# A change to a kernel

A Trainium2 kernel in raw Bass. Each change is traced through the code before it is run; then its result is given, and at the end why.

## The inputs

The reference program's inputs, by name, type and shape:

~~~text
L0_attn_x: bfloat16 [1, 2048, 256]
L0_attn_Wq: bfloat16 [256, 256]
L0_attn_bq: bfloat16 [256]
L0_attn_Wk: bfloat16 [256, 64]
L0_attn_bk: bfloat16 [64]
L0_attn_Wv: bfloat16 [256, 64]
L0_attn_bv: bfloat16 [64]
L0_attn_Wo: bfloat16 [256, 256]
L0_ffn_gate_w: float32 [8, 256]
L0_ffn_w_gate: float32 [8, 256, 176]
L0_ffn_w_up: float32 [8, 256, 176]
L0_ffn_w_down: float32 [8, 176, 256]
L0_ffn_sw_gate: float32 [256, 704]
L0_ffn_sw_up: float32 [256, 704]
L0_ffn_sw_down: float32 [704, 256]
L0_ffn_shared_gate_w: float32 [256, 1]
~~~

## The kernel

This version passes the check below. Parts that the changes do not touch are left out, as marked.

~~~python
from contextlib import ExitStack
import numpy as np
import concourse.bass as bass
from concourse import mybir
P = 128
T = 2048
HID = 256
HEADS, KV_HEADS, D = 16, 4, 16
GROUP = HEADS // KV_HEADS
E, TOP, I, IS = 8, 2, 176, 704
ROPE_BASE = 1000000.0
SCALE = float(D) ** -0.5
KT = HID // P
NT = T // P
BLK = 512
NB = T // BLK
TPB = BLK // P
HALF = 2
TURNS = KV_HEADS // HALF
ROW = 32
EPT = P // E
ET = I // EPT
ST = -(-IS // P)
FT = ET + ST
SUB = 256
CHUNKS = T // SUB
CPB = CHUNKS // TURNS
LOGITS = E + 1
NEG = -3.0e38
M_BANKS, E_BANKS, GU_BANKS = 2, 2, 2
P_RING = 8
FFN_BIAS, SCORE_BIAS, SCORE_FIRST, FFN_LATE = 5000.0, 2000.0, 300.0, 1000.0
QTE_RING = 4
F_RING = 3
PIECE = 1088
NEG_ROW = D
ALU = mybir.AluOpType
ACT = mybir.ActivationFunctionType
F32, F32R, BF16 = mybir.dt.float32, mybir.dt.float32r, mybir.dt.bfloat16
AX = mybir.AxisListType
BLOCKS = [(0, qb) for qb in range(NB)] + [(1, qb) for qb in reversed(range(NB))]
def width(i, kb):
    return min(BLK, (i + 1) * P - kb * BLK)
def key_tiles(b):
    return TPB * (BLOCKS[b][1] + 1)
def first_query(b, j):
    return max(0, (j - TPB * BLOCKS[b][1]) * P)
def on_diagonal(b, j):
    return j >= TPB * BLOCKS[b][1]
def plan_body():
    steps = []
    clock = {"pe": 0.0, "dve": 0.0, "act": 0.0, "pool": 0.0}
    done = {}
    handover = {"pe": 460.0, "dve": 380.0, "act": 420.0, "pool": 380.0}
    def length(step):
        kind = step[0]
        if kind in ("score", "max"):
            w = width(step[2], step[3])
            diag = P if step[3] == BLOCKS[step[1]][1] else 0
            return w + diag if kind == "score" else 160 + 2.5 * w
        if kind in ("escore", "exp"):
            w = BLK - first_query(step[1], step[2])
            return w if kind == "escore" else 120 + 2.0 * w
        if kind == "values":
            return 150 + BLK - first_query(step[1], step[2])
        return {"negate": 1100, "causal": 1500, "turn_max": 512, "join": 820, "out": 1150, "turn_out": 1040,
                "divide": 2400, "gate_up": 2090, "tanh": 640, "silu": 810, "weigh": 1650, "hidden": 810,
                "high": 740, "low": 1650, "down": 1570, "chunk_out": 1150}[kind]
    maxima, probs = [], []
    for b, (_, qb) in enumerate(BLOCKS):
        for i in range(TPB * qb, TPB * (qb + 1)):
            maxima += [("score", b, i, kb, h) for kb in range(qb + 1) for h in range(GROUP)]
        for j in range(key_tiles(b)):
            probs += [("escore", b, j, h) for h in range(GROUP)]
    tiles = [(c, t) for c in range(CPB) for t in range(FT)]
    blocks = range(len(BLOCKS))
    streams = {
        "score": ("pe", maxima), "turn_max": ("pe", [("turn_max", b) for b in blocks]),
        "escore": ("pe", probs), "values": ("pe", [("values", b, j) for b in blocks for j in range(key_tiles(b))]),
        "causal": ("pool", [("causal", b, j) for b in blocks for j in range(key_tiles(b)) if on_diagonal(b, j)]),
        "turn_out": ("pe", [("turn_out", b) for b in blocks]),
        "exp": ("act", [("exp", *s[1:]) for s in probs]), "out": ("act", [("out", b) for b in blocks]),
        "gate_up": ("pe", [("gate_up", *s) for s in tiles]), "tanh": ("act", [("tanh", *s) for s in tiles]),
        "silu": ("dve", [("silu", *s) for s in tiles]), "weigh": ("pool", [("weigh", *s) for s in tiles]),
        "hidden": ("dve", [("hidden", *s) for s in tiles]), "high": ("act", [("high", *s) for s in tiles]),
        "low": ("pool", [("low", *s) for s in tiles]), "down": ("pe", [("down", *s) for s in tiles]),
        "chunk_out": ("act", [("chunk_out", c) for c in range(CPB)]),
    }
    at = {kind: 0 for kind in streams}
    slots = []
    slots_done = [0.0, 0.0]
    emptied = 0
    pe_attention = pe_ffn = 0.0
    pe_done = {"score": 0.0, "escore": 0.0}
    pe_all = {kind: sum(length(s) for s in streams[kind][1]) for kind in pe_done}
    sums = [sum(length(s) for kind in kinds for s in streams[kind][1])
            for kinds in (("score", "turn_max", "escore", "values", "turn_out"), ("gate_up", "down"))]
    def needs(kind, n, step):
        def of(other, m):
            return [streams[other][1][m]] if m >= 0 else []
        if kind == "turn_max":
            return [("negate", step[1])] + of("out", step[1] - QTE_RING)
        if kind == "score":
            return of("turn_max", step[1] - 2)
        if kind == "escore":
            return of("exp", n - E_BANKS) + ([("join", step[1])] if step[2] == 0 else [])
        if kind == "exp":
            return of("escore", n) + of("values", n // GROUP - P_RING // GROUP)
        if kind == "values":
            return of("exp", GROUP * n + GROUP - 1) + ([("causal", *step[1:])] if on_diagonal(*step[1:]) else []) + (of("out", step[1] - 1) if step[2] == 0 else [])
        if kind == "out":
            return [("values", step[1], key_tiles(step[1]) - 1)] + ([("divide", step[1] - 1)] if step[1] else [])
        if kind == "causal":
            return [("exp", *step[1:], GROUP - 1)]
        if kind == "turn_out":
            return of("out", n)
        if kind == "chunk_out":
            return [("down", step[1], FT - 1)]
        return {"gate_up": lambda: of("hidden", n - GU_BANKS), "tanh": lambda: of("gate_up", n),
                "silu": lambda: of("tanh", n), "weigh": lambda: of("silu", n),
                "hidden": lambda: of("weigh", n) + of("low", n - 2),
                "high": lambda: of("hidden", n) + of("down", n - F_RING), "low": lambda: of("high", n),
                "down": lambda: of("low", n) + (of("chunk_out", step[1] - 1) if step[2] == 0 else [])}[kind]()
    while True:
        best = None
        for kind, (engine, queue) in streams.items():
            n = at[kind]
            if n == len(queue):
                continue
            step = queue[n]
            need = needs(kind, n, step)
            if any(d not in done for d in need):
                continue
            ready = max([done[d] for d in need], default=0.0)
            if kind in ("score", "turn_max", "turn_out"):
                if len(slots) - emptied >= M_BANKS:
                    continue
                ready = max(ready, slots_done[len(slots)])
            start = max(clock[engine], ready)
            order = start
            if kind in ("gate_up", "down"):
                order += FFN_BIAS * (pe_ffn / sums[1] - pe_attention / sums[0]) + FFN_LATE
            if kind == "score":
                order += SCORE_BIAS * (pe_done["score"] / pe_all["score"] - pe_done["escore"] / pe_all["escore"]) - SCORE_FIRST
            if best is None or order < best[0]:
                best = (order, start, kind, engine, step, False)
        if emptied < len(slots):
            step = slots[emptied]
            source = {"max": "score", "join": "turn_max", "divide": "turn_out"}[step[0]]
            start = max(clock["dve"], done[(source, *step[1:])])
            if best is None or start < best[0]:
                best = (start, start, step[0], "dve", step, True)
        if best is None:
            return steps
        _, start, kind, engine, step, from_slot = best
        steps.append(step)
        clock[engine] = start + length(step)
        done[step] = clock[engine] + handover[engine]
        if from_slot:
            emptied += 1
            slots_done.append(done[step])
            if kind == "max" and step[2:] == (TPB * (BLOCKS[step[1]][1] + 1) - 1, BLOCKS[step[1]][1], GROUP - 1):
                step = ("negate", step[1])
                steps.append(step)
                clock[engine] += length(step)
                done[step] = clock[engine] + handover[engine]
        else:
            at[kind] += 1
            if kind in ("score", "turn_max", "turn_out"):
                slots.append(({"score": "max", "turn_max": "join", "turn_out": "divide"}[kind], *step[1:]))
            if kind in pe_done:
                pe_done[kind] += length(step)
            if kind in ("gate_up", "down"):
                pe_ffn += length(step)
            elif engine == "pe":
                pe_attention += length(step)
def build(nc, a, out):
    steps = plan_body()
    n_units = sum(s[0] == "score" for s in steps)
    n_blocks = len(BLOCKS)
    n_exps = sum(s[0] == "exp" for s in steps)
    n_values = n_exps // GROUP
    n_tiles = CPB * FT
    n_causal = n_blocks * TPB
    m_slots = n_units + 2 * n_blocks
    scr_q = nc.dram_tensor("scr_q", (HEADS * D // P, P, T), BF16, kind="Internal").ap()
    scr_k = nc.dram_tensor("scr_k", (KV_HEADS, D, T), BF16, kind="Internal").ap()
    scr_y = nc.dram_tensor("scr_y", (CHUNKS, P, SUB // P, HID), F32, kind="Internal").ap()
    scr_x = nc.dram_tensor("scr_x", (CHUNKS, P, KT, SUB), F32, kind="Internal").ap()
    scr_e = nc.dram_tensor("scr_e", (CHUNKS, SUB // P, P, P), F32, kind="Internal").ap()
    scr_g = nc.dram_tensor("scr_g", (CHUNKS, SUB), F32, kind="Internal").ap()
    with ExitStack() as ctx:
        def sb(name, shape, dt):
            return ctx.enter_context(nc.sbuf_tensor(name, shape, dt))
        def sem(name):
            return ctx.enter_context(nc.semaphore(name))
        ps_m = ctx.enter_context(nc.psum_tensor("ps_m", [P, M_BANKS, BLK], F32))
        ps_e = ctx.enter_context(nc.psum_tensor("ps_e", [P, E_BANKS, BLK], F32))
        ps_gu = ctx.enter_context(nc.psum_tensor("ps_gu", [P, GU_BANKS, 2, SUB], F32))
        ps_o = ctx.enter_context(nc.psum_tensor("ps_o", [P, BLK], F32))
        ps_d = ctx.enter_context(nc.psum_tensor("ps_d", [P, SUB // P, HID], F32))
        w_gu = [sb(f"w_gu{n}", [P, KT, 2, FT, P], F32R) for n in range(2)]
        w_dn = [sb(f"w_dn{n}", [P, FT, HID], F32R) for n in range(2)]
# ... lines 204 to 207 left out
        x_c = sb("x_c", [P, 2, KT, SUB], F32R)
# ... lines 209 to 217 left out
        SPLITS = 3
        room = sb("room", [P, SPLITS * PIECE], F32)
        work = room[:, 0:12 * SUB].rearrange("p (n a b) -> p n a b", n=6, a=2)
        tanh, act_g, act_c, h_sb = (work[:, n, :, :] for n in range(4))
        y_buf = work[:, 4:6, :, :].rearrange("p n a b -> p n (a b)")
        h_hi = sb("h_hi", [P, F_RING, SUB], F32R)
        h_lo = sb("h_lo", [P, F_RING, SUB], F32R)
# ... lines 225 to 255 left out
        gate = sb("gate", [P, 2, NT], F32)
# ... lines 257 to 270 left out
        n_pieces = n_gu + FT * HID // PIECE
# ... lines 272 to 287 left out
        s_hi, s_lo = sem("s_hi"), sem("s_lo")
# ... lines 289 to 301 left out
        gu_full = sem("gu_full")
        t_ok, a_ok, ac_ok, h_ok = sem("t_ok"), sem("a_ok"), sem("ac_ok"), sem("h_ok")
        hi_ok, lo_ok = sem("hi_ok"), sem("lo_ok")
        dn_done = sem("dn_done")
        d_copied = sem("d_copied")
# ... lines 307 to 317 left out
        flat_src = [a["wgu"].rearrange("p k g t n -> p (k g t n)"), a["wdn"].rearrange("p t n -> p (t n)")]
        def piece(gate_up, down, n):
            if n < n_gu:
                return gate_up[:, n * PIECE:(n + 1) * PIECE]
            return down[:, (n - n_gu) * PIECE:(n - n_gu + 1) * PIECE]
        def raw(n):
            return places[n] if n < 2 * SPLITS else places[n % SPLITS]
        def part(which, n):
            return piece(gu_flat[which], dn_flat[which], n)
        KINDS = 3
        GROUPS = [slice(0, TPB), slice(TPB, NT)]
        ROOT_AT = 1
        block = ctx.enter_context(nc.Block())
        def load_group(sp, half, turn):
            for h in range(GROUP):
                src = scr_q[bass.ds(turn, 1), half * 64 + h * D:half * 64 + (h + 1) * D, :]
                sp.dma_start(q_st[ROW * h:ROW * h + D, half, :], src.rearrange("o p t -> (o p) t"))\
                    .then_inc(st_q[half], 16)
                src = scr_k[bass.ds(turn * HALF + half, 1), :, :]
                sp.dma_start(k_z[ROW * h:ROW * h + D, half, h, :], src.rearrange("o p t -> (o p) t"))\
                    .then_inc(st_q[half], 16)
            sp.dma_start(v_st[:, half, :, :],
                         v_all[:, :, bass.ds(turn * HALF + half, 1), :].rearrange("p n o c -> p n (o c)"))\
                .then_inc(st_q[half], 16)
        ST_Q = 16 * (2 * GROUP + 1)
        def load_input(sp, c, chunk):
            sp.dma_start(x_c[:, c % 2, :, :].bitcast(F32), scr_x[bass.ds(chunk, 1)].rearrange("o p k t -> (o p) k t"))\
                .then_inc(st_x[c % 2], 16)
        def load_weights(sp, c, chunk):
            sp.dma_start(c_c[:, c % 2, 0, :].rearrange("p (i t) -> p i t", t=P),
                         scr_e[bass.ds(chunk, 1)].rearrange("o i p t -> p (o i) t")).then_inc(st_c[c % 2], 16)
            sp.dma_start(c_c[:, c % 2, 1, :], scr_g[bass.ds(chunk, 1), :].broadcast_to([P, SUB]))\
                .then_inc(st_c[c % 2], 16)
        ST_C = 16 * 2
        @block.sync
        def _(sp):
            sp.dma_start(x_in[:, 0:TPB, :], x_tiles[:, 0:TPB, :]).then_inc(s_x[0], 16)
            sp.dma_start(ident[:, :], a["ident"]).then_inc(s_id, 16)
            sp.dma_start(w_tmp[:, 0:KT * 4 * P + KT * 3 * 64], a["wqkv"]).then_inc(s_wqk, 16)
            sp.dma_start(bias_q[:, :, :], a["bq"]).then_inc(s_wqk, 16)
            sp.dma_start(bias_k[:, :], a["bk"]).then_inc(s_wqk, 16)
# ... lines 359 to 388 left out
            for h in range(GROUP):
                sp.dma_start(k_z[ROW * h + NEG_ROW:ROW * h + NEG_ROW + 2, 0, h, :], a["ones"]).then_inc(s_ones, 16)
            sp.wait_ge(s_v, NB)
            for n in range(KINDS):
                sp.wait_ge(s_qsaved[n], 16 * NB)
            sp.wait_ge(s_ones, 16 * GROUP)
            load_group(sp, 0, 0)
            sp.wait_ge(s_xsaved, 16 * CHUNKS)
            sp.wait_ge(s_rt, NB)
            for c in range(2):
                load_input(sp, c, c)
# ... lines 400 to 410 left out
            with sp.Fori(0, TURNS) as turn:
# ... lines 412 to 417 left out
                for step in steps:
                    if step[0] == "weigh" and step[2] == FT - 1:
                        c = step[1]
                        sp.wait_ge(ac_ok, turn * n_tiles + (c + 1) * FT)
                        sp.sem_inc(sp_waited, 1)
                        chunk = this_chunk + c + 2 if c < CPB - 2 else other_chunk + (c + 2 - CPB)
                        load_input(sp, c, chunk)
                        load_weights(sp, c, chunk)
                    if step[0] == "chunk_out":
                        c = step[1]
                        sp.wait_ge(d_copied, turn * CPB + c + 1 + 1)
                        sp.sem_inc(sp_waited, 1)
                        sp.dma_start(scr_y[bass.ds(this_chunk + c, 1)].rearrange("o p t c -> (o p) (t c)"),
                                     y_buf[:, c % 2, :]).then_inc(y_saved, 16)
                        sp.wait_ge(y_saved, turn * (16 * CPB) + 16 * (c + 1))
                        sp.sem_inc(y_free, 1)
                    if step == ("divide", NB - 1):
                        sp.wait_ge(on_ok, turn * n_blocks + NB + 1)
                        sp.sem_inc(sp_waited, 1)
                        load_group(sp, 0, other)
            sp.wait_ge(st_q[0], ST_Q * (TURNS + 1))
            sp.dma_start(x_ep, x_tiles).then_inc(ep_x, 16)
            for n in range(CHUNKS - 2):
                if n == 4:
                    sp.wait_ge(h_ok, TURNS * n_tiles + GU_BANKS)
                sp.dma_start(y_ep[n], scr_y[n]).then_inc(ep_y[n], 16)
            for n in range(NT // 2):
# ... lines 445 to 452 left out
        def _(pool):
# ... lines 454 to 458 left out
            for n in range(n_pieces):
                pool.wait_ge(s_hi, n + 1)
                nc.gpsimd.tensor_tensor(part(1, n), raw(n), part(0, n).bitcast(F32),
                                        ALU.subtract).then_inc(s_lo, 1)
                pool.wait_ge(s_lo, n + 1)
                following = n + 2 * SPLITS if n < SPLITS else n + SPLITS
                if n < SPLITS or 2 * SPLITS <= n < n_pieces - SPLITS:
                    pool.dma_start(raw(n), piece(*flat_src, following)).then_inc(s_raw[following], 16)
                if n == 2 * SPLITS - 1:
                    nc.gpsimd.memset(k_z[:, 0, :, :].rearrange("p h t -> p (h t)").bitcast(F32), 0.0)\
                        .then_inc(s_zero, 1)
            pool.wait_ge(s_rt, NB)
            nc.gpsimd.memset(k_z[:, 1, :, :].rearrange("p h t -> p (h t)").bitcast(F32), 0.0).then_inc(s_zero, 1)
            with pool.Fori(0, TURNS) as turn:
                n_w = n_l = 0
                for step in steps:
# ... lines 475 to 485 left out
                    if step[0] == "weigh":
                        _, c, t = step
                        if t == 0:
                            pool.wait_ge(st_c[c % 2], turn * (ST_C * CPB // 2) + ST_C * (c // 2 + 1))
                        pool.wait_ge(a_ok, turn * n_tiles + n_w + 1)
                        nc.gpsimd.tensor_tensor(act_c[:, n_w % 2, :], act_g[:, n_w % 2, :],
                                                c_c[:, c % 2, 0 if t < ET else 1, :], ALU.mult).then_inc(ac_ok, 1)
                        n_w += 1
                    if step[0] == "low":
# ... lines 495 to 500 left out
        def _(act):
            def root(group):
                tiles = GROUPS[group]
                act.wait_ge(s_var, group + 1)
                nc.scalar.activation(std_b[:, tiles], var_b[:, tiles], ACT.Sqrt).then_inc(s_std, 1)
            def split(n):
                act.wait_ge(s_raw[n], 16)
                nc.scalar.copy(part(0, n), raw(n)).then_inc(s_hi, 1)
            root(0)
            for b in range(NB):
                for n in range(KINDS):
                    rows = 64 if n == 2 else P
                    for rot in range(2):
# ... lines 514 to 516 left out
                        if b:
                            act.wait_ge(s_qsaved[n], 16 * b)
                        act.activation(qk_ev[0:rows, n, rot, :], ps_banks[m % 4][0:rows, :],
                                       ACT.Identity, bias=bias).then_inc(s_qkev, 1)
                    if b == 0 and n == ROOT_AT:
                        root(1)
                if b:
                    act.wait_ge(s_xsaved, 32 * b)
                    act.wait_ge(s_rt, b)
                for c in range(BLK // SUB):
                    lo = b * BLK + c * SUB
                    nc.scalar.copy(x_c[:, c, :, :], x_t[:, :, lo:lo + SUB]).then_inc(s_xr, 1)
                if b < NB - 1:
                    for n in range(SPLITS * b, SPLITS * (b + 1)):
                        split(n)
            act.wait_ge(s_lg, 1)
            nc.scalar.activation(pr[:, :, :], pr[:, :, :], ACT.Exp).then_inc(s_pr, 1)
            nc.scalar.activation(gate[:, 0, :], lg[:, :, E], ACT.Tanh, scale=0.5).then_inc(s_pr, 1)
            for n in range(SPLITS * (NB - 1), n_pieces):
                split(n)
            act.nop().then_inc(e_exp, E_BANKS)
            act.nop().then_inc(o_copied, QTE_RING)
            act.nop().then_inc(d_copied, 1)
            with act.Fori(0, TURNS) as turn:
                n_x = n_g = n_h = 0
                for step in steps:
                    if step[0] == "exp":
                        _, b, j, h = step
                        off = first_query(b, j)
                        act.wait_ge(e_full, turn * n_exps + n_x + 1)
                        act.wait_ge(pv_done, turn * n_values + n_x // GROUP + 1)
                        nc.scalar.activation(prob[:, n_x % P_RING, off:], ps_e[:, n_x % E_BANKS, off:],
                                             ACT.Exp, scale=SCALE).then_inc(e_exp, 1)
                        n_x += 1
                    if step[0] == "out":
                        b = step[1]
                        values_so_far = sum(key_tiles(n) for n in range(b + 1))
                        act.wait_ge(pv_done, turn * n_values + values_so_far + P_RING // GROUP)
                        act.wait_ge(on_ok, turn * n_blocks + b + 1)
                        nc.scalar.copy(o_sb[:, :], ps_o[:, :]).then_inc(o_copied, 1)
                    if step[0] == "tanh":
                        act.wait_ge(gu_full, turn * n_tiles + n_g + 1)
                        nc.scalar.activation(tanh[:, n_g % 2, :], ps_gu[:, n_g % GU_BANKS, 0, :], ACT.Tanh,
                                             scale=0.5).then_inc(t_ok, 1)
                        n_g += 1
                    if step[0] == "high":
                        act.wait_ge(h_ok, turn * n_tiles + n_h + GU_BANKS + 1)
                        act.wait_ge(dn_done, turn * n_tiles + n_h + 1)
                        nc.scalar.copy(h_hi[:, n_h % F_RING, :], h_sb[:, n_h % 2, :]).then_inc(hi_ok, 1)
                        n_h += 1
                    if step[0] == "chunk_out":
                        c = step[1]
                        act.wait_ge(dn_done, turn * n_tiles + (c + 1) * FT + F_RING)
                        act.wait_ge(y_free, turn * CPB + c + 1)
                        nc.scalar.copy(y_buf[:, c % 2, :],
                                       ps_d[:, :, :].rearrange("p a b -> p (a b)")).then_inc(d_copied, 1)
            for n in range(1, NB, 2):
                act.wait_ge(ep_tp, n + 1)
                for k in range(KT):
                    last = nc.scalar.copy(o_t[k][:, n * BLK:(n + 1) * BLK], turned[n % 2][:, k, :])
                last.then_inc(ep_t[n], 1)
            for n in range(NT // 2):
                act.wait_ge(ep_p, n + 1)
                nc.scalar.copy(at_b[:, 2 * n:2 * n + 2, :],
                               ps_gu[:, n % GU_BANKS, :, :]).then_inc(ep_b, 1)
        @block.vector
        def _(dve):
            chain = [0]
            def link(ins):
                chain[0] += 1
                ins.then_inc(s_dve, 1)
                dve.wait_ge(s_dve, chain[0])
            def statistics(group):
# ... lines 590 to 600 left out
                nc.vector.tensor_copy(mean_f[:, tiles], mean_b[:, tiles])
                nc.vector.tensor_scalar(var_b[:, tiles], var_b[:, tiles], 1e-5, None, ALU.add).then_inc(s_var, 1)
            def roots(group):
                tiles = GROUPS[group]
                dve.wait_ge(s_std, group + 1)
                dve.wait_ge(s_var, group + 1)
                link(nc.vector.reciprocal(rstd[:, tiles], std_b[:, tiles]))
            def norm(b):
                tiles = range(TPB * b, TPB * (b + 1))
                for n in tiles:
                    last = nc.vector.tensor_scalar(x_in[:, n, :], x_in[:, n, :], mean_f[:, n:n + 1], None,
                                                   ALU.subtract)
                link(last)
                for n in tiles:
                    last = nc.vector.tensor_scalar(x_in[:, n, :], x_in[:, n, :], rstd[:, n:n + 1], None, ALU.mult)
                last.then_inc(s_xn, 1)
            def store_xt(b):
                dve.wait_ge(s_xtp, b + 1)
                nc.vector.tensor_copy(x_t[:, :, b * BLK:(b + 1) * BLK],
                                      ps_d[:, :, :].rearrange("p a b -> p (a b)").bitcast(BF16)
                                      .rearrange("p (k t) -> p k t", k=KT)).then_inc(s_xt, 1)
            def rope(b):
                dve.wait_ge(s_tab[b % 2], 16 * (b // 2 + 1))
                for n in range(KINDS):
                    rows = 64 if n == 2 else P
                    dve.wait_ge(s_qkev, (b * KINDS + n) * 2 + 2)
                    for rot in range(2):
                        last = nc.vector.tensor_tensor(qk_ev[0:rows, n, rot, :], qk_ev[0:rows, n, rot, :],
                                                       cos_sin[0:rows, rot, (b % 2) * BLK:(b % 2 + 1) * BLK], ALU.mult)
                    link(last)
                    nc.vector.tensor_tensor(qk_ev[0:rows, n, 0, :], qk_ev[0:rows, n, 0, :], qk_ev[0:rows, n, 1, :],
                                            ALU.add).then_inc(s_rope, 1)
            def values(b):
                dve.wait_ge(s_vp, b + 1)
                bias = bias_v[:, :].rearrange("p (g d) -> p g d", d=D)
                for i in range(TPB):
                    last = nc.vector.tensor_tensor(v_all[:, TPB * b + i, :, 0:D],
                                                   ps_o[:, i * 64:(i + 1) * 64].rearrange("p (g d) -> p g d", d=D),
                                                   bias, ALU.add)
                last.then_inc(s_v, 1)
# ... lines 641 to 651 left out
            for b in range(NB):
# ... lines 653 to 656 left out
                if b + 1 < NB:
                    store_xt(b + 1)
            dve.wait_ge(s_rt, NB)
            dve.wait_ge(s_const, 64)
            logit_ps = ps_e[:, 0, 0:NT * 2 * LOGITS].rearrange("p (n s l) -> p n s l", n=NT, s=2)
            def per_token(ap):
                return ap.unsqueeze(2).broadcast_to([P, NT, E])
# ... lines 664 to 672 left out
            def per_expert(ap):
                return ap.unsqueeze(1).broadcast_to([P, NT, E])
# ... lines 675 to 694 left out
            nc.vector.tensor_tensor(pr[:, :, :], pr[:, :, :], per_token(st16[:, 1, :]), ALU.mult).then_inc(s_cx, 1)
            nc.vector.tensor_scalar(gate[:, 1, :], gate[:, 0, :], 1.0, 0.25, ALU.add, ALU.mult).then_inc(s_cx, 1)
            dve.wait_ge(s_ct, 1)
            nc.vector.tensor_copy(c_t[:, 0, :], ps_d[:, 0, 0:P]).then_inc(s_cc, 1)
            nc.vector.tensor_copy(c_t[0:NT, 1, :], ps_d[0:NT, 0, P:2 * P]).then_inc(s_cc, 1)
            nc.vector.engine_nop().then_inc(m_free, M_BANKS)
            nc.vector.engine_nop().then_inc(h_ok, GU_BANKS)
            nc.vector.engine_nop().then_inc(on_ok, 1)
            nc.vector.engine_nop().then_inc(lo_ok, 2)
            nc.vector.engine_nop().then_inc(y_free, 2)
            with dve.Fori(0, TURNS) as turn:
                n_m = n_g = n_h = 0
                chained = [0]
                def own(ins):
                    chained[0] += 1
                    ins.then_inc(mx_ok, 1)
                    dve.wait_ge(mx_ok, turn * (2 * n_blocks) + chained[0])
                for step in steps:
                    if step[0] == "max":
                        _, b, i, kb, h = step
                        dve.wait_ge(m_full, turn * m_slots + n_m + 1)
                        nc.vector.tensor_reduce(mx[:, i % TPB, h, kb:kb + 1], ps_m[:, n_m % M_BANKS, 0:width(i, kb)],
                                                AX.X, ALU.max).then_inc(m_free, 1)
                        n_m += 1
                    if step[0] == "negate":
                        b = step[1]
                        dve.wait_ge(m_free, turn * m_slots + n_m + M_BANKS)
                        own(nc.vector.tensor_reduce(negc[:, :, :], mx[:, :, :, 0:BLOCKS[b][1] + 1], AX.X, ALU.max,
                                                    negate=True))
# ... lines 724 to 727 left out
                    if step[0] == "join":
                        b = step[1]
                        half, qb = BLOCKS[b]
                        dve.wait_ge(m_full, turn * m_slots + n_m + 1)
                        dve.wait_ge(o_copied, turn * n_blocks + b + 1)
                        bank = ps_m[:, n_m % M_BANKS, :].bitcast(BF16)[:, 0:BLK]
                        nc.vector.tensor_tensor(qte[:, b % QTE_RING, :], bank,
                                                q_st[:, half, qb * BLK:(qb + 1) * BLK], ALU.add).then_inc(qte_ready, 1)
                        dve.wait_ge(qte_ready, turn * n_blocks + b + 1)
                        dve.sem_inc(m_free, 1)
                        n_m += 1
                    if step[0] == "divide":
                        b = step[1]
                        half, qb = BLOCKS[b]
                        dve.wait_ge(m_full, turn * m_slots + n_m + 1)
                        bank = ps_m[:, n_m % M_BANKS, :].rearrange("p (t h r) -> p t h r", t=TPB, h=GROUP)
                        nc.vector.reciprocal(o_rec[:, :, :], bank[:, :, :, D]).then_inc(rec_ok, 1)
                        dve.wait_ge(rec_ok, turn * n_blocks + b + 1)
                        for t in range(TPB):
                            dst = o_all[:, TPB * qb + t, bass.ds(turn * P + half * 64, 64)]\
                                .rearrange("p (h d) -> p h d", h=GROUP)
                            ins = nc.vector.tensor_tensor(dst, bank[:, t, :, 0:D],
                                                          o_rec[:, t, :].unsqueeze(2).broadcast_to([P, GROUP, D]),
                                                          ALU.mult)
                            ins.then_inc(m_free if t == TPB - 1 else div_ok, 1)
                        dve.wait_ge(m_free, turn * m_slots + n_m + 1 + M_BANKS)
                        dve.sem_inc(on_ok, 1)
                        n_m += 1
                    if step[0] == "silu":
                        dve.wait_ge(t_ok, turn * n_tiles + n_g + 1)
                        nc.vector.scalar_tensor_tensor(out=act_g[:, n_g % 2, :], in0=tanh[:, n_g % 2, :], scalar=1.0,
                                                       in1=ps_gu[:, n_g % GU_BANKS, 0, :], op0=ALU.add,
                                                       op1=ALU.mult).then_inc(a_ok, 1)
                        n_g += 1
                    if step[0] == "hidden":
                        dve.wait_ge(ac_ok, turn * n_tiles + n_h + 1)
                        dve.wait_ge(lo_ok, turn * n_tiles + n_h + 1)
                        nc.vector.tensor_tensor(h_sb[:, n_h % 2, :], ps_gu[:, n_h % GU_BANKS, 1, :],
                                                act_c[:, n_h % 2, :], ALU.mult).then_inc(h_ok, 1)
                        n_h += 1
            for n in range(0, NB, 2):
# ... lines 769 to 773 left out
            for n in range(NT // 2):
# ... lines 775 to 781 left out
                else:
                    dve.wait_ge(y_free, TURNS * CPB + 2)
                    dve.wait_ge(d_copied, TURNS * CPB + 1)
                nc.vector.tensor_tensor(y_ep[n], y_ep[n], at_b[:, tiles, :],
                                        ALU.add).then_inc(ep_o, 1)
        @block.tensor
        def _(pe):
            def transposes(b):
                pe.wait_ge(s_xn, b + 1)
                bank = ps_d[:, :, :].rearrange("p a b -> p (a b)").bitcast(BF16)
                for k in range(KT):
                    for i in range(TPB):
                        last = pe.transpose(bank[:, k * BLK + i * P:k * BLK + (i + 1) * P],
                                            x_in[:, TPB * b + i, k * P:(k + 1) * P], ident[:, :])
                last.then_inc(s_xtp, 1)
# ... lines 797 to 816 left out
                                             x_t[:, k, b * BLK:(b + 1) * BLK], start=(k == 0), stop=(k == KT - 1))
                        last.then_inc(s_qk, 1)
                if b + 1 < NB:
                    transposes(b + 1)
                if b == 0:
                    pe.wait_ge(s_wr, 1)
                pe.wait_ge(s_xr, 2 * b + 2)
                for i in range(TPB):
                    col = (TPB * b + i) * 2 * LOGITS
                    for k in range(KT):
                        last = pe.matmul(ps_e[:, 0, col:col + 2 * LOGITS], x_c[:, i // 2, k, (i % 2) * P:(i % 2 + 1) * P],
                                         w_r[:, k, :, :].rearrange("p s l -> p (s l)"),
                                         start=(k == 0), stop=(k == KT - 1))
                last.then_inc(s_rt, 1)
            pe.wait_ge(s_const, 64)
            pe.wait_ge(s_cx, 2)
            pe.transpose(ps_d[:, 0, 0:P], pr[:, :, :].rearrange("p n e -> p (n e)"), ident_f[:, :])
            pe.transpose(ps_d[0:NT, 0, P:2 * P], gate[:, 1, :], ident_f[:, :]).then_inc(s_ct, 1)
            pe.nop().then_inc(pv_done, P_RING // GROUP)
            pe.nop().then_inc(dn_done, F_RING)
            with pe.Fori(0, TURNS) as turn:
                n_m = n_x = n_v = n_g = n_n = 0
                for step in steps:
                    if step[0] == "score":
                        _, b, i, kb, h = step
                        half, qb = BLOCKS[b]
                        w = width(i, kb)
                        if b % NB == 0 and i % TPB == 0 and kb == 0 and h == 0:
                            pe.wait_ge(st_q[half], turn * ST_Q + ST_Q)
                        bank = ps_m[:, n_m % M_BANKS, 0:w]
                        pe.wait_ge(m_free, turn * m_slots + n_m + 1)
                        mm = pe.matmul(bank, q_st[:, half, i * P:(i + 1) * P],
                                       k_z[:, half, h, kb * BLK:kb * BLK + w], start=True, stop=kb < qb)
                        if kb == qb:
                            mm = pe.matmul(bank[:, w - P:w], ident[:, :], mask_m[:, :], start=False, stop=True)
                        mm.then_inc(m_full, 1)
                        n_m += 1
                    if step[0] == "turn_max":
                        b = step[1]
                        pe.wait_ge(c_ready, turn * n_blocks + b + 1)
                        pe.wait_ge(m_free, turn * m_slots + n_m + 1)
                        bank = ps_m[:, n_m % M_BANKS, :].bitcast(BF16)
                        for t in range(TPB):
                            mm = pe.transpose(bank[:, t * P:(t + 1) * P], cmat[:, b % QTE_RING, t, :], ident[:, :])
                        mm.then_inc(m_full, 1)
                        n_m += 1
                    if step[0] == "escore":
# ... lines 864 to 868 left out
                        bank = ps_e[:, n_x % E_BANKS, :]
                        pe.wait_ge(e_exp, turn * n_exps + n_x + 1)
                        mm = pe.matmul(bank[:, off:], k_z[:, half, h, j * P:(j + 1) * P],
                                       qte[:, b % QTE_RING, off:], start=True, stop=True)
                        mm.then_inc(e_full, 1)
                        n_x += 1
                    if step[0] == "values":
                        _, b, j = step
                        half = BLOCKS[b][0]
                        off = first_query(b, j)
                        pe.wait_ge(e_exp, turn * n_exps + GROUP * (n_v + 1) + E_BANKS)
                        if on_diagonal(b, j):
                            pe.wait_ge(causal_ok, turn * n_causal + TPB * b + j - TPB * BLOCKS[b][1] + 1)
                        if j == 0:
                            pe.wait_ge(o_copied, turn * n_blocks + b + QTE_RING)
                        for h in range(GROUP):
                            mm = pe.matmul(ps_o[ROW * h:ROW * (h + 1), off:], v_st[:, half, j, :],
                                           prob[:, (GROUP * n_v + h) % P_RING, off:],
                                           start=(j == 0), stop=(j == key_tiles(b) - 1), skip_group_check=True)
                        mm.then_inc(pv_done, 1)
                        n_v += 1
                    if step[0] == "turn_out":
                        b = step[1]
                        pe.wait_ge(o_copied, turn * n_blocks + b + QTE_RING + 1)
                        pe.wait_ge(m_free, turn * m_slots + n_m + 1)
                        for t in range(TPB):
                            mm = pe.transpose(ps_m[:, n_m % M_BANKS, t * P:(t + 1) * P], o_sb[:, t * P:(t + 1) * P],
                                              ident_f[:, :])
                        mm.then_inc(m_full, 1)
                        n_m += 1
                    if step[0] == "gate_up":
                        _, c, t = step
                        if c == 0 and t == 0:
                            pe.wait_ge(s_lo, n_pieces)
                        if t == 0:
                            pe.wait_ge(st_x[c % 2], turn * (16 * CPB // 2) + 16 * (c // 2 + 1))
                        pe.wait_ge(h_ok, turn * n_tiles + n_g + 1)
                        for g in range(2):
                            for k in range(KT):
                                for part in range(2):
                                    mm = pe.matmul(ps_gu[:, n_g % GU_BANKS, g, :], w_gu[part][:, k, g, t, :],
                                                   x_c[:, c % 2, k, :], start=(k == 0 and part == 0),
                                                   stop=(k == KT - 1 and part == 1))
                        mm.then_inc(gu_full, 1)
                        n_g += 1
                    if step[0] == "down":
                        _, c, t = step
                        pe.wait_ge(lo_ok, turn * n_tiles + n_n + 2 + 1)
                        if t == 0:
                            pe.wait_ge(d_copied, turn * CPB + c + 1)
                        for m in range(SUB // P):
                            tokens = slice(m * P, (m + 1) * P)
                            for n, (hp, wp) in enumerate(((h_hi, 0), (h_hi, 1), (h_lo, 0))):
                                mm = pe.matmul(ps_d[:, m, :], hp[:, n_n % F_RING, tokens], w_dn[wp][:, t, :],
                                               start=(t == 0 and m == 0 and n == 0), stop=(t == FT - 1 and n == 2),
                                               skip_group_check=True)
                        mm.then_inc(dn_done, 1)
                        n_n += 1
            pe.wait_ge(m_free, TURNS * m_slots + M_BANKS)
            for n in range(NB):
                if n >= 2:
                    pe.wait_ge(ep_t[n - 2], 1)
                bank = ps_m[:, n % 2, :].bitcast(BF16)
                for k in range(KT):
                    for t in range(TPB):
                        mm = pe.transpose(bank[:, k * BLK + t * P:k * BLK + (t + 1) * P],
                                          o_all[:, TPB * n + t, k * P:(k + 1) * P], ident[:, :])
                mm.then_inc(ep_tp, 1)
            for n in range(NT // 2):
                pe.wait_ge(ep_t[n // 2], 1)
                if n >= GU_BANKS:
                    pe.wait_ge(ep_b, n - GU_BANKS + 1)
                for t in range(2):
                    for k in range(KT):
                        mm = pe.matmul(ps_gu[:, n % GU_BANKS, t, :], o_t[k][:, (2 * n + t) * P:(2 * n + t + 1) * P],
                                       wo[:, k, :], start=(k == 0), stop=(k == KT - 1))
                mm.then_inc(ep_p, 1)
def host_layout(inputs):
    def arr(name):
        return np.ascontiguousarray(np.asarray(inputs[name]))
    def rows(w):
        return w.reshape(KT, P, *w.shape[1:]).swapaxes(0, 1)
    def rotated(w, n):
        w = w.reshape(*w.shape[:-1], n, 2, D // 2)
        return w[..., ::-1, :].reshape(*w.shape[:-3], n * D)
    def twins(w, n):
        return np.stack([w, rotated(w, n)], axis=-2)
# ... lines 956 to 974 left out
    tables = np.stack([np.tile(cos, (P // D, 1)), np.tile(sin, (P // D, 1))], axis=1)
# ... lines 976 to 994 left out
def kernel(**inputs):
# ... lines 996 to 999 left out
    for name, value in host_layout(inputs).items():
        value = np.ascontiguousarray(value)
        arrays[f"in_{name}"] = value
        args[name] = nc.dram_tensor(f"in_{name}", value.shape, mybir.dt.from_np(value.dtype), kind="ExternalInput").ap()
    out = nc.dram_tensor("out_0", (1, T, HID), F32, kind="ExternalOutput").ap()
# ... lines 1005 to 1008 left out
~~~

## The check

Each version is built for the chip and then run in the instruction-level simulator with its race detector on. The run must end, and the outputs must be finite and agree with the reference within bounds. A version can fail by a data race, a semaphore race, a deadlock, NaN or inf, wrong values, a read of memory that it has not written, or a refusal by the build. The simulator fills memory that was never written with NaN and refuses most reads of bytes that still belong to an earlier tile.

## Change 1, to the kernel above

~~~diff
--- before.py
+++ after.py
@@ -29,7 +29,8 @@
 NEG = -3.0e38
 M_BANKS, E_BANKS, GU_BANKS = 2, 2, 2
 P_RING = 8
-FFN_BIAS, SCORE_BIAS, SCORE_FIRST, FFN_LATE = 5000.0, 2000.0, 300.0, 1000.0
+AHEAD = 1
+FFN_BIAS, SCORE_BIAS, SCORE_FIRST, FFN_LATE = 2000.0, 226.0, 79.0, 245.0
 QTE_RING = 4
 F_RING = 3
 PIECE = 1088
@@ -38,7 +39,7 @@
 ACT = mybir.ActivationFunctionType
 F32, F32R, BF16 = mybir.dt.float32, mybir.dt.float32r, mybir.dt.bfloat16
 AX = mybir.AxisListType
-BLOCKS = [(0, qb) for qb in range(NB)] + [(1, qb) for qb in reversed(range(NB))]
+BLOCKS = [(0, qb) for qb in (0, 1, 2, 3)] + [(1, qb) for qb in (0, 3, 2, 1)]
 def width(i, kb):
     return min(BLK, (i + 1) * P - kb * BLK)
 def key_tiles(b):
@@ -64,8 +65,8 @@
         if kind == "values":
             return 150 + BLK - first_query(step[1], step[2])
         return {"negate": 1100, "causal": 1500, "turn_max": 512, "join": 820, "out": 1150, "turn_out": 1040,
-                "divide": 2400, "gate_up": 2090, "tanh": 640, "silu": 810, "weigh": 1650, "hidden": 810,
-                "high": 740, "low": 1650, "down": 1570, "chunk_out": 1150}[kind]
+                "divide": 2400, "gate": 1045, "up": 1045, "tanh": 640, "silu": 810, "weigh": 1650, "hidden": 810,
+                "high": 740, "low": 1650, "down": 785, "rest": 785, "chunk_out": 1150}[kind]
     maxima, probs = [], []
     for b, (_, qb) in enumerate(BLOCKS):
         for i in range(TPB * qb, TPB * (qb + 1)):
@@ -74,13 +75,15 @@
             probs += [("escore", b, j, h) for h in range(GROUP)]
     tiles = [(c, t) for c in range(CPB) for t in range(FT)]
     blocks = range(len(BLOCKS))
+    FFN_KINDS = ("gate", "up", "down", "rest")
     streams = {
         "score": ("pe", maxima), "turn_max": ("pe", [("turn_max", b) for b in blocks]),
         "escore": ("pe", probs), "values": ("pe", [("values", b, j) for b in blocks for j in range(key_tiles(b))]),
         "causal": ("pool", [("causal", b, j) for b in blocks for j in range(key_tiles(b)) if on_diagonal(b, j)]),
         "turn_out": ("pe", [("turn_out", b) for b in blocks]),
         "exp": ("act", [("exp", *s[1:]) for s in probs]), "out": ("act", [("out", b) for b in blocks]),
-        "gate_up": ("pe", [("gate_up", *s) for s in tiles]), "tanh": ("act", [("tanh", *s) for s in tiles]),
+        "gate": ("pe", [("gate", *s) for s in tiles]), "up": ("pe", [("up", *s) for s in tiles]),
+        "rest": ("pe", [("rest", *s) for s in tiles]), "tanh": ("act", [("tanh", *s) for s in tiles]),
         "silu": ("dve", [("silu", *s) for s in tiles]), "weigh": ("pool", [("weigh", *s) for s in tiles]),
         "hidden": ("dve", [("hidden", *s) for s in tiles]), "high": ("act", [("high", *s) for s in tiles]),
         "low": ("pool", [("low", *s) for s in tiles]), "down": ("pe", [("down", *s) for s in tiles]),
@@ -94,14 +97,14 @@
     pe_done = {"score": 0.0, "escore": 0.0}
     pe_all = {kind: sum(length(s) for s in streams[kind][1]) for kind in pe_done}
     sums = [sum(length(s) for kind in kinds for s in streams[kind][1])
-            for kinds in (("score", "turn_max", "escore", "values", "turn_out"), ("gate_up", "down"))]
+            for kinds in (("score", "turn_max", "escore", "values", "turn_out"), FFN_KINDS)]
     def needs(kind, n, step):
         def of(other, m):
             return [streams[other][1][m]] if m >= 0 else []
         if kind == "turn_max":
             return [("negate", step[1])] + of("out", step[1] - QTE_RING)
         if kind == "score":
-            return of("turn_max", step[1] - 2)
+            return of("turn_max", step[1] - AHEAD)
         if kind == "escore":
             return of("exp", n - E_BANKS) + ([("join", step[1])] if step[2] == 0 else [])
         if kind == "exp":
@@ -115,11 +118,12 @@
         if kind == "turn_out":
             return of("out", n)
         if kind == "chunk_out":
-            return [("down", step[1], FT - 1)]
-        return {"gate_up": lambda: of("hidden", n - GU_BANKS), "tanh": lambda: of("gate_up", n),
+            return [("rest", step[1], FT - 1)]
+        return {"gate": lambda: of("hidden", n - GU_BANKS), "up": lambda: of("gate", n),
+                "rest": lambda: of("down", n), "tanh": lambda: of("up", n),
                 "silu": lambda: of("tanh", n), "weigh": lambda: of("silu", n),
                 "hidden": lambda: of("weigh", n) + of("low", n - 2),
-                "high": lambda: of("hidden", n) + of("down", n - F_RING), "low": lambda: of("high", n),
+                "high": lambda: of("hidden", n) + of("rest", n - F_RING), "low": lambda: of("high", n),
                 "down": lambda: of("low", n) + (of("chunk_out", step[1] - 1) if step[2] == 0 else [])}[kind]()
     while True:
         best = None
@@ -138,7 +142,7 @@
                 ready = max(ready, slots_done[len(slots)])
             start = max(clock[engine], ready)
             order = start
-            if kind in ("gate_up", "down"):
+            if kind in FFN_KINDS:
                 order += FFN_BIAS * (pe_ffn / sums[1] - pe_attention / sums[0]) + FFN_LATE
             if kind == "score":
                 order += SCORE_BIAS * (pe_done["score"] / pe_all["score"] - pe_done["escore"] / pe_all["escore"]) - SCORE_FIRST
@@ -170,7 +174,7 @@
                 slots.append(({"score": "max", "turn_max": "join", "turn_out": "divide"}[kind], *step[1:]))
             if kind in pe_done:
                 pe_done[kind] += length(step)
-            if kind in ("gate_up", "down"):
+            if kind in FFN_KINDS:
                 pe_ffn += length(step)
             elif engine == "pe":
                 pe_attention += length(step)
@@ -835,7 +839,7 @@
             pe.nop().then_inc(pv_done, P_RING // GROUP)
             pe.nop().then_inc(dn_done, F_RING)
             with pe.Fori(0, TURNS) as turn:
-                n_m = n_x = n_v = n_g = n_n = 0
+                n_m = n_x = n_v = 0
                 for step in steps:
                     if step[0] == "score":
                         _, b, i, kb, h = step
@@ -896,34 +900,38 @@
                                               ident_f[:, :])
                         mm.then_inc(m_full, 1)
                         n_m += 1
-                    if step[0] == "gate_up":
+                    if step[0] in ("gate", "up"):
                         _, c, t = step
-                        if c == 0 and t == 0:
-                            pe.wait_ge(s_lo, n_pieces)
-                        if t == 0:
+                        tile = c * FT + t
+                        g = 0 if step[0] == "gate" else 1
+                        if g == 0 and t == 0:
+                            if c == 0:
+                                pe.wait_ge(s_lo, n_pieces)
                             pe.wait_ge(st_x[c % 2], turn * (16 * CPB // 2) + 16 * (c // 2 + 1))
-                        pe.wait_ge(h_ok, turn * n_tiles + n_g + 1)
-                        for g in range(2):
-                            for k in range(KT):
-                                for part in range(2):
-                                    mm = pe.matmul(ps_gu[:, n_g % GU_BANKS, g, :], w_gu[part][:, k, g, t, :],
-                                                   x_c[:, c % 2, k, :], start=(k == 0 and part == 0),
-                                                   stop=(k == KT - 1 and part == 1))
-                        mm.then_inc(gu_full, 1)
-                        n_g += 1
-                    if step[0] == "down":
+                        if g == 0:
+                            pe.wait_ge(h_ok, turn * n_tiles + tile + 1)
+                        for k in range(KT):
+                            for half_w in range(2):
+                                mm = pe.matmul(ps_gu[:, tile % GU_BANKS, g, :], w_gu[half_w][:, k, g, t, :],
+                                               x_c[:, c % 2, k, :], start=(k == 0 and half_w == 0),
+                                               stop=(k == KT - 1 and half_w == 1))
+                        if g == 1:
+                            mm.then_inc(gu_full, 1)
+                    if step[0] in ("down", "rest"):
                         _, c, t = step
-                        pe.wait_ge(lo_ok, turn * n_tiles + n_n + 2 + 1)
-                        if t == 0:
-                            pe.wait_ge(d_copied, turn * CPB + c + 1)
-                        for m in range(SUB // P):
-                            tokens = slice(m * P, (m + 1) * P)
-                            for n, (hp, wp) in enumerate(((h_hi, 0), (h_hi, 1), (h_lo, 0))):
-                                mm = pe.matmul(ps_d[:, m, :], hp[:, n_n % F_RING, tokens], w_dn[wp][:, t, :],
-                                               start=(t == 0 and m == 0 and n == 0), stop=(t == FT - 1 and n == 2),
-                                               skip_group_check=True)
-                        mm.then_inc(dn_done, 1)
-                        n_n += 1
+                        tile = c * FT + t
+                        m = 0 if step[0] == "down" else 1
+                        if m == 0:
+                            pe.wait_ge(lo_ok, turn * n_tiles + tile + 2 + 1)
+                            if t == 0:
+                                pe.wait_ge(d_copied, turn * CPB + c + 1)
+                        tokens = slice(m * P, (m + 1) * P)
+                        for n, (hp, wp) in enumerate(((h_hi, 0), (h_hi, 1), (h_lo, 0))):
+                            mm = pe.matmul(ps_d[:, m, :], hp[:, tile % F_RING, tokens], w_dn[wp][:, t, :],
+                                           start=(t == 0 and m == 0 and n == 0), stop=(t == FT - 1 and n == 2),
+                                           skip_group_check=True)
+                        if m == 1:
+                            mm.then_inc(dn_done, 1)
             pe.wait_ge(m_free, TURNS * m_slots + M_BANKS)
             for n in range(NB):
                 if n >= 2:
~~~

### Trace

1. The diff, hunk by hunk.
 - Constants: `AHEAD = 1`; the four planner biases get new numbers. No buffer is touched.
 - `BLOCKS`: the half-1 order becomes qb 0, 3, 2, 1. This touches b-to-qb indexing everywhere.
 - `length`: keys `gate`, `up`, `rest` replace `gate_up`, and `down` is halved.
 - `streams`, `FFN_KINDS`, `sums`: four FFN kinds on PE.
 - `needs`: score depends on `turn_max` b-1; `up` on `gate`, `rest` on `down`; `tanh` on `up`; `high` and `chunk_out` on `rest`.
 - Ordering and accounting lines use `FFN_KINDS`.
 - PE body: `gate`/`up` write the two halves of a `ps_gu` bank, and only `up` increments `gu_full`. `down`/`rest` write the two halves of `ps_d`, and only `rest` increments `dn_done`. `n_g`, `n_n` give way to `tile = c * FT + t`.

2. Names and counts. E=8, so EPT=16 and ET=11; ST=6; FT=17; CPB=4; n_tiles=68. `tile` runs 0..67 in stream order, the values `n_g` and `n_n` took. `FFN_KINDS` is defined before `sums` uses it. No printed engine branch matches `gate_up`: SP uses `weigh`, `chunk_out`, `divide`; ACT, Pool and DVE use kinds that survive. `half_w` keeps `half` intact. All new keys have lengths.

3. Can the planner stall and return a truncated list? Score of b needs `turn_max` b-1; that needs `negate` b-1, which follows the last max of b-1, and `out` b-5. `out` b-5 needs values, exps and `join` b-5, and `divide` b-6. None of these needs a score of b. Slots empty as soon as their source is done, so two unemptied slots never block for ever. In the FFN, `gate` n needs `hidden` n-2, `up` n needs `gate` n, `high` n needs `rest` n-3, and `rest` needs `down`, which needs `low`. Every edge points to a smaller index or an earlier stage, so the list is complete.

4. Deadlock at run time: does each wait point to a step earlier in the list? `gate` waits `h_ok >= turn*68 + tile + 1`; with the initial 2, tile 0 and 1 pass at once, tile 2 needs one hidden, tile 67 needs hidden 65. That is `hidden` n-2. `down` waits `lo_ok >= tile + 3`, initial 2, so `low` of the same tile. `d_copied >= c + 1`, initial 1: chunk 0 passes, chunk 3 needs three copies, which is `chunk_out` 2. `high` waits `dn_done >= n_h + 1`, initial 3: tile 3 needs one `rest`, namely 0. `chunk_out` waits `(c+1)*17 + 3`, that is 17 rests for c=0. `st_x` for chunk c comes from SP at `weigh` (c-2, 16), and `gate` (c,0) follows `hidden` (c-1, 15), later in the list. Each engine walks the same list in order, so these waits form no cycle.

5. `up` carries no `h_ok` wait. Can it overwrite a bank still being read? `up` n comes after `gate` n on PE, and `gate` n waited for hidden n-2, the last reader of bank n%2 (tanh and silu of that tile come before it through `t_ok`, `a_ok`, `ac_ok`). `gate` n+1 may fall between `gate` n and `up` n, but it writes the other bank. The `gate` wait therefore covers `up`.

6. Accumulation bits in `ps_gu`. One tile is 2 x 256 x 4 = 2048 bytes, one bank. `up` starts with `start=True` and clears the whole bank's bits. The PSUM page of the Trainium skill says that such a start clears bits and not data, so the finished `gate` half survives. The `gate` group has already stopped at `k == KT - 1 and half_w == 1`; nothing adds to it later. No engine reads between, since tanh waits on `gu_full`, which only `up` raises.

7. Accumulation bits in `ps_d`, also one bank. For t=0: `down` m=0, n=0 is the only start; `rest` m=1 finds clear bits, overwrites at n=0 and adds at n=1, 2. For t=5: neither starts, both add. For t=16: `stop` on n=2. Can `down` (c,1) precede `rest` (c,0)? Possibly, but it has no start and uses columns 0..255, while `rest` uses 256..511. Can `down` (c+1,0) with its start precede `rest` (c,16)? It needs `chunk_out` c, which waits for all 17 rests. MATMULs start and complete in program order, so `rest`'s increment covers `down`.

8. Rings. `h_hi` slot tile%3 is read by both halves; `high` n+3 waits for `rest` n, the later one. `h_lo` is written by Pool's `low` in lines left out; the planner puts it after `high`, and the printed `down` waits on `lo_ok`. `x_c[c%2]` is reloaded after `ac_ok >= (c+1)*17`; that chain runs back through `a_ok`, `t_ok` and `gu_full` to `up` (c,16), the last reader. Tanh n reuses `tanh[n%2]` after `gu_full`, behind `gate` n's wait on hidden n-2, so silu n-2 is done.

9. The new block order. b=4 is (1,0): first unit i=0, kb=0, h=0, so `b % NB == 0` still triggers `pe.wait_ge(st_q[half], ...)` for half 1 exactly once. b=5 is (1,3), first i=12. `negate` for b=4 reads `mx[..., 0:1]`, freshly written; b=5 reads four columns, all written for kb 0..3. `values` for b=4 has 4 tiles, all diagonal; `causal_ok` waits for 16+j+1, four per block. At j=0 `first_query` is 0, so the start covers all 512 columns of `ps_o`. `values_so_far` and the endings are computed from `BLOCKS`; total key tiles stay 80 and exps 320.

10. Does the half-0 reload still wait for everything? `step == ("divide", NB - 1)` is b=3, (0,3), the last half-0 block. `on_ok >= turn*8 + 5` means four divides, after values, escores and `join` of block 3. The half-1 load is in lines left out; its counts per turn do not move, though its text cannot be checked here.

11. AHEAD of 1 only tightens: scores of b now follow `turn_max` b-1 where b-2 sufficed. `qte` slot b%4 waits for `out` b-4 through `o_copied >= turn*8 + b + 1`, initial 4. Cross-turn, `cmat[0]` of turn 1 is written after turn-1 scores, which follow turn 0's `turn_max` 4 on PE.

12. Epilogue. PE's last `down` waited for all `low`, hence all `hidden`, before it reuses `ps_gu`; removing the combined step dropped none of that. SP's `h_ok >= TURNS*68 + 2` still implies every `up`. Where `x_ep` and `y_ep` lie is left out; the semaphore totals they follow are unchanged.

13. Semaphores: `gu_full` and `dn_done` keep one increment per tile and one looping producer, 68 per turn. No new producer is mixed into a wait.

14. Weighing: no fault follows from the printed lines. The riskiest new access is `rest` writing the second half of `ps_d` with no start and no wait of its own; it is closed by `"rest": lambda: of("down", n)` together with `down`'s waits on PE. What stays open is only left-out text that might depend on the block order. The forecast is that the version passes.

Verdict before the run: it passes the check (chance of passing: 90 in 100).

### Result

The version passed the check.

## Why change 1 passed

A near version failed with a data race:

~~~text
RaceCondition: Single-core race (core 0)
READ(h_lo) without proper synchronization with prior op WRITE(h_lo) which is Pool instruction #93, but this READ is only synchronized with Pool instructions through #92.
Prior Instruction I-683 :  PL TensorTensor wait:S[hi_ok]>=R[Pool_tmp_672] out=[dt.float32r@h_lo_set+512:[[768, 128], [1, 256]]] in=[dt.float32@room_set+1536:[[3264, 128], [1, 256]], dt.float32@h_hi_set+512:[[768, 128], [1, 256]]] op=AluOpType.subtract  update:S[lo_ok]++1
[cut]
~~~

From that version to this one (the hunks that bear on the fault; 2 others are left out):

~~~diff
--- before.py
+++ after.py
@@ -840,5 +840,5 @@
             pe.nop().then_inc(dn_done, F_RING)
             with pe.Fori(0, TURNS) as turn:
-                n_m = n_x = n_v = n_g = n_n = 0
+                n_m = n_x = n_v = 0
                 for step in steps:
                     if step[0] == "score":
@@ -903,4 +903,5 @@
                     if step[0] in ("gate", "up"):
                         _, c, t = step
+                        tile = c * FT + t
                         g = 0 if step[0] == "gate" else 1
                         if g == 0 and t == 0:
@@ -909,28 +910,27 @@
                             pe.wait_ge(st_x[c % 2], turn * (16 * CPB // 2) + 16 * (c // 2 + 1))
                         if g == 0:
-                            pe.wait_ge(h_ok, turn * n_tiles + n_g + 1)
+                            pe.wait_ge(h_ok, turn * n_tiles + tile + 1)
                         for k in range(KT):
                             for half_w in range(2):
-                                mm = pe.matmul(ps_gu[:, n_g % GU_BANKS, g, :], w_gu[half_w][:, k, g, t, :],
+                                mm = pe.matmul(ps_gu[:, tile % GU_BANKS, g, :], w_gu[half_w][:, k, g, t, :],
                                                x_c[:, c % 2, k, :], start=(k == 0 and half_w == 0),
                                                stop=(k == KT - 1 and half_w == 1))
                         if g == 1:
                             mm.then_inc(gu_full, 1)
-                            n_g += 1
                     if step[0] in ("down", "rest"):
                         _, c, t = step
+                        tile = c * FT + t
                         m = 0 if step[0] == "down" else 1
                         if m == 0:
-                            pe.wait_ge(lo_ok, turn * n_tiles + n_n + 2 + 1)
+                            pe.wait_ge(lo_ok, turn * n_tiles + tile + 2 + 1)
                             if t == 0:
                                 pe.wait_ge(d_copied, turn * CPB + c + 1)
                         tokens = slice(m * P, (m + 1) * P)
                         for n, (hp, wp) in enumerate(((h_hi, 0), (h_hi, 1), (h_lo, 0))):
-                            mm = pe.matmul(ps_d[:, m, :], hp[:, n_n % F_RING, tokens], w_dn[wp][:, t, :],
+                            mm = pe.matmul(ps_d[:, m, :], hp[:, tile % F_RING, tokens], w_dn[wp][:, t, :],
                                            start=(t == 0 and m == 0 and n == 0), stop=(t == FT - 1 and n == 2),
                                            skip_group_check=True)
                         if m == 1:
                             mm.then_inc(dn_done, 1)
-                            n_n += 1
             pe.wait_ge(m_free, TURNS * m_slots + M_BANKS)
             for n in range(NB):
~~~

The riskiest place is `rest`: it reads `h_hi` and `h_lo` with no wait of its own and relies on the `lo_ok` wait in `down`. The planner does not keep the pairs adjacent. `"rest": lambda: of("down", n)` ties `rest` n to `down` n, but within a chunk nothing makes `down` n+1 wait for `rest` n; only at a chunk's first tile does `chunk_out` stand between them.

The passing version takes its index from the step, `tile = c * FT + t`. `down` n therefore waits `lo_ok >= turn * n_tiles + tile + 2 + 1`, and `rest` n reads the same slot `tile % F_RING`, whatever falls between.

The near version used `n_n`, advanced only when `m == 1`. In the order down n, down n+1, rest n, rest n+1, the second `down` waits for and reads tile n again. `rest` n+1 then reads slot n+1, for which no `lo_ok` wait was made. The message fits: the read is ordered through Pool #92, while the write is #93, the `subtract` at `h_lo_set+512`, which is slot 2 of a ring of three 256-element slots. The reading instruction is cut from the message, so `rest` is the likely reader.

`n_g` had the same weakness for `gate` and `up`; no run shows that one failing. In the kernel before the change, one step did both halves, so its counters could not split. The rule comes from the code: a wait covers the tile it counts and the tiles before it, not a later one.

On a chip. No chip run of this version is shown, and a pass in the simulator leaves that open.

The trace in hindsight. The forecast was right. Step 7 was closest to deciding it: it allowed `down` (c,1) before `rest` (c,0), the crossing that breaks the near version. Step 2 noted that `tile` takes the values of `n_n`, and step 14 named `rest` without a wait as the riskiest access. The trace did not say outright that the index must not come from a counter advanced only in the second half once pairs can cross; steps 2, 7 and 14 together imply it. Step 5 did the like for `gate` n+1 between `gate` n and `up` n.

Steps 8, 10 and 12 leaned on left-out lines: Pool's `low`, the half-1 load, and where `x_ep` and `y_ep` lie. The pass settles these for the simulator only.

To carry over. When one step is split into two that a planner may interleave with the next tile's, check that both halves take slot index and wait count from, for example, the step itself, and not from a counter advanced in the second half.
